# A change to a kernel

A Trainium2 kernel in raw Bass. Each change is traced through the code before it is run; then its result is given, and at the end why.

## The inputs

From the reference program:

~~~python
kernel_name = 'mk_decoder_postln_d2_seqx_r8_f597c8'
~~~

The reference program's inputs, by name, type and shape:

~~~text
x: float32 [32, 128, 128]
ctx_1024: float32 [32, 128, 128]
L0_attn_Wq: float32 [128, 2048]
L0_attn_Wk: float32 [128, 2048]
L0_attn_Wv: float32 [128, 2048]
L0_attn_Wo: float32 [2048, 128]
L0_attn_omega: float32 [16, 32]
L0_attn_mu_raw: float32 [16]
L0_attn_sigma_raw: float32 [16]
L0_attn_eta_raw: float32 [16]
L0_attn_gamma_raw: float32 [16]
L0_attn_tau: float32 [16]
L0_attn_nu_raw: float32 [16]
L0_xattn_igate_w: float32 [8, 384]
L0_xattn_igate_b: float32 [8]
L0_xattn_fgate_w: float32 [8, 384]
L0_xattn_fgate_b: float32 [8]
L0_xattn_ln_scale: float32 [128]
L0_ffn_gate_w: float32 [128, 8]
L0_ffn_gate_b: float32 [8]
L0_ffn_sh_w1: float32 [128, 512]
L0_ffn_sh_b1: float32 [512]
L0_ffn_sh_w2: float32 [512, 128]
L0_ffn_sh_b2: float32 [128]
L0_ffn_ew1: float32 [8, 128, 512]
L0_ffn_eb1: float32 [8, 512]
L0_ffn_ew2: float32 [8, 512, 128]
L0_ffn_eb2: float32 [8, 128]
L1_attn_Wqt: float32 [128, 32]
L1_attn_Wkt: float32 [128, 32]
L1_attn_Wqs: float32 [128, 96]
L1_attn_Wks: float32 [128, 96]
L1_attn_Wv: float32 [128, 128]
L1_attn_Wout: float32 [128, 128]
L1_attn_bout: float32 [128]
L1_attn_w_sigma: float32 [1]
L1_xattn_W: float32 [128, 256]
L1_xattn_b: float32 [128]
L1_ffn_gate_w: float32 [8, 128]
L1_ffn_lb_bias: float32 [8]
L1_ffn_expert_gate_w: float32 [8, 64, 128]
L1_ffn_expert_up_w: float32 [8, 64, 128]
L1_ffn_expert_down_w: float32 [8, 128, 64]
L1_ffn_shared_gate_w: float32 [128, 128]
L1_ffn_shared_up_w: float32 [128, 128]
L1_ffn_shared_down_w: float32 [128, 128]
~~~

## The kernel

This version passes the check below. Parts that the changes do not touch are left out, as marked.

~~~python
import math
from contextlib import ExitStack
import concourse.bass as bass
from concourse import mybir
B, N, D = 32, 128, 128
GB = 4
G = B // GB
W = GB * N
H0, DH0 = 16, 64
H1, DH1 = 8, 16
E0, I0 = 8, 512
CH = I0 // 128
# ... lines 13 to 15 left out
QUADS, SLOTS = 4, H2 // 4
# ... lines 17 to 21 left out
def tally(g, ahead, per, k):
    return g * per + (ahead * per + k)
def decoder(nc, a, out, x5_scratch, x5T_scratch):
# ... lines 25 to 28 left out
    with ExitStack() as ctx:
        def sb(name, *shape, dtype=fp32):
            return ctx.enter_context(nc.sbuf_tensor(name, list(shape), dtype))
        def sem(name):
            return ctx.enter_context(nc.semaphore(name))
        bank = [ctx.enter_context(nc.psum_tensor(f"bank{i}", [128, W], fp32)) for i in range(8)]
        def rows(ap, d=D):
            return ap[:, 0:GB * d].rearrange("p (b d) -> p b d", b=GB)
        work = sb("work", 128, 24 * W)
        wk = [work[:, i * W:(i + 1) * W] for i in range(24)]
        streamed = ("x_row", "x_T", "ctx_row", "ctx_T")
        phase2 = ("w_g1", "w_u1", "w_d1", "sel2")
        res = {name: sb("sb_" + name, *a[name].shape) for name in a
# ... lines 42 to 48 left out
        ident, dist, mask_ij, mask_ji, tramp, cols = (res[k] for k in
# ... lines 50 to 74 left out
        x_row, x_T, ctx_T = sb("x_row", 128, GB, D), sb("x_T", 128, W), sb("ctx_T", 128, W)
        v1 = sb("v1", 128, GB, H1, DH1 + 1)
        act_row = [sb(f"act_row{i}", 128, GB, D) for i in range(2)]
        act_T, seq_T = sb("act_T", 128, W), sb("seq_T", 128, W)
        row_x = sb("row_x", 128, GB, D)
        resid_x, resid_a = rows(wk[21]), rows(wk[22])
        hid = [sb(f"hid{c}", 128, W)[:] for c in range(CH)]
        moe_bias, acc = sb("moe_bias", 128, GB, D), sb("acc", 128, GB, D)
        class Norm:
            def __init__(self, name, like=None):
                if like is None:
                    self.st, self.mv = sb(name + "_st", 128, GB, 6), sb(name + "_mv", 128, GB, 2)
                    self.ln, self.rstd = sb(name + "_ln", 128, GB), sb(name + "_rstd", 128, GB)
                else:
                    self.st, self.mv, self.ln, self.rstd = like.st, like.mv, like.ln, like.rstd
                self.stats, self.ready, self.out = sem(name + "_stats"), sem(name + "_ready"), sem(name + "_out")
        norm_x, norm_t = Norm("norm_x"), Norm("norm_t")
        nrm = sb("nrm", 128, 2, 8)
        norm_rows = sb("norm_rows", 128, 2, N)
        negmax = sb("negmax", 128, 2, GB)
        esum = sb("esum", 128, 4, GB)
        rsum = sb("rsum", 128, 2, GB)
        gate = [wk[6 + i][0:8, :] for i in range(6)]
        aT, eM = sb("aT", 128, GB, H1), sb("eM", 128, GB, H1)
# ... lines 99 to 109 stand in the diff
        sel = sb("sel", 128, GB, E1)
        logit1, sel1 = sb("logit1", 128, G, GB, E1), sb("sel1", 128, G + 1, GB, E1)
        router_sum = sb("router_sum", 128, 2, E1)
        wmean = sb("wmean", 8, 4)
        selT, sel2b = sb("selT", 8, W, dtype=bf16), sb("sel2b", 8, PAIRS, 128, dtype=bf16)
        wmean_row = sb("wmean_row", 128, PAIRS)
        loaded, loaded_first, tables, par_a, par_v = (sem(n) for n in (
            "loaded", "loaded_first", "tables", "par_a", "par_v"))
        in_x, in_ctx = sem("in_x"), sem("in_ctx")
        chain_v, chain_a = sem("chain_v"), sem("chain_a")
        q_proj, k_proj, v_proj = sem("q_proj"), sem("k_proj"), sem("v_proj")
        q_parts, k_parts, qk_rot = sem("q_parts"), sem("k_parts"), sem("qk_rot")
        squares, norms, norms_sb, diag_done = sem("squares"), sem("norms"), sem("norms_sb"), sem("diag_done")
        norm_sums, norm_sums_sb = sem("norm_sums"), sem("norm_sums_sb")
        v_sb, score, maha, log_done = sem("v_sb"), sem("score"), sem("maha"), sem("log_done")
        logits, exped, prob, prob_T, prob_T_sb = (sem(n) for n in
                                                  ("logits", "exped", "prob", "prob_T", "prob_T_sb"))
        fold, fold_sb, sums_inv, head_out = (sem(n) for n in ("fold", "fold_sb", "sums_inv", "head_out"))
        x_tr, x_T_sb, t_tr, t_T_sb = (sem(n) for n in ("x_tr", "x_T_sb", "t_tr", "t_T_sb"))
        attn_out, ctx_read, v2_clear = sem("attn_out"), sem("ctx_read"), sem("v2_clear")
        bias_ps, bias_in, half_down = sem("bias_ps"), sem("bias_in"), sem("half_down")
        gates, gate_v, gate_a, gate_rows, gate_T, gate_aT, gate_eM = (sem(n) for n in (
            "gates", "gate_v", "gate_a", "gate_rows", "gate_T", "gate_aT", "gate_eM"))
        gate_max, gate_tot = sem("gate_max"), sem("gate_tot")
        mx_bc, arg_done, dmat, ctx_masked, qk1, c_done, num = (sem(n) for n in (
            "mx_bc", "arg_done", "dmat", "ctx_masked", "qk1", "c_done", "num"))
        rt_logit, rt_v, rt_a, rt_w, rt_wT, rt_wT_sb, xb_done = (sem(n) for n in (
            "rt_logit", "rt_v", "rt_a", "rt_w", "rt_wT", "rt_wT_sb", "xb_done"))
        up, gelu, down, moe_acc = sem("up"), sem("gelu"), sem("down"), sem("moe_acc")
# ... lines 139 to 144 stand in the diff
        in2_all = 16 * (len(phase2) + 4)
        tot, sums_done, in2, selT_ps, selT_sb = (sem(n) for n in ("tot", "sums_done", "in2", "selT_ps", "selT_sb"))
        gup, silu, h_done, y4, out_done = (sem(n) for n in ("gup", "silu", "h_done", "y4", "out_done"))
        norm_f = Norm("norm_f", norm_t)
        block = ctx.enter_context(nc.Block())
        def expert(k):
            return k + 1 if k < E0 else 0
# ... lines 152 to 156 left out
        def _(sp):
            for name in for_tables:
                sp.dma_start(res[name][:], a[name]).then_inc(loaded_first, 16)
            for name in rest:
                sp.dma_start(res[name][:], a[name]).then_inc(loaded, 16)
# ... lines 162 to 170 left out
            with sp.Fori(0, G - 1) as g:
# ... lines 172 to 174 left out
                sp.dma_start(x5_scratch[bass.ds(g, 1)].rearrange("g p n -> (g p) n"),
                             act_row[0][:].rearrange("p b d -> p (b d)")).then_inc(stored, 16)
# ... lines 177 to 179 left out
            sp.wait_ge(attn_out, G)
# ... lines 181 to 187 left out
            sp.dma_start(x5_all[:, g], act_row[0][:].rearrange("p b d -> p (b d)")).then_inc(in2, 16)
            with sp.Fori(0, G) as g:
                sp.wait_ge(norm_f.out, g + 2)
                sp.dma_start(out[bass.ds(g, 1)].rearrange("g b t d -> t (g b) d"),
                             act_row[0][:]).then_inc(out_done, 16)
            sp.wait_ge(out_done, 16 * G + 16)
        @block.vector
        def _(dve):
            v = nc.vector
            count = [0]
            def link(ins):
                count[0] += 1
                ins.then_inc(chain_v, 1)
                dve.wait_ge(chain_v, count[0])
# ... lines 202 to 302 left out
            def attn0_slot(s, g, d):
                n = lambda k: tally(g, d, H0, k)
                h = s - 5
                if 0 <= h < H0:
# ... lines 307 to 309 left out
                    v.reciprocal(rsum[:, h % 2, :], esum[:, h % 4, :]).then_inc(sums_inv, 1)
# ... lines 311 to 378 left out
            def xattn(g, d):
# ... lines 380 to 407 left out
                link(v.reciprocal(rden[:], den[:]))
                hr = act_row[1][:].rearrange("p b (h d) -> p b h d", h=H1)
                for i in range(2):
                    last = v.tensor_tensor(hr[:, 2 * i:2 * i + 2], nv[i][:, :, :, 0:DH1],
                                           rden[:, 2 * i:2 * i + 2].unsqueeze(3).broadcast_to([128, 2, H1, DH1]),
                                           ALU.mult)
                link(last)
                norm(norm_x, g, 1, act_row[1], resid_x, ahead=d)
                dve.wait_ge(norm_x.out, tally(g, d, LNS, 2))
                link(v.tensor_tensor(resid_x, resid_x, res["ln_scale"][:].unsqueeze(1).broadcast_to([128, GB, D]),
                                     ALU.mult))
                link(v.tensor_tensor(resid_x, resid_x, row_x[:], ALU.add))
                norm(norm_x, g, 2, resid_x, act_row[1], ahead=d)
            def context_sum():
                v.tensor_reduce(csum[:], rows(ctx_T), X, ALU.add).then_inc(ctx_read, 1)
            pr, oh1, oh2, t, ex = (r[:] for r in rt)
            m1, m2, r, ssum, rs = (q[:] for q in r1)
            def router_softmax(g, d):
                dve.wait_ge(rt_logit, tally(g, d, 1, 1))
                link(v.tensor_tensor(pr, bank[7][:, 0:32].rearrange("p (b e) -> p b e", b=GB),
# ... lines 428 to 435 stand in the diff
                top2(pr, oh1, oh2, m1, m2, t, r)
                link(v.tensor_tensor(ssum, m1, m2, ALU.add))
                link(v.tensor_scalar(ssum, ssum, 1.0e-9, None, ALU.add))
                link(v.reciprocal(rs, ssum))
                link(v.tensor_tensor(oh1, oh1, bc(m1), ALU.mult))
# ... lines 441 to 450 stand in the diff
                if k == 0:
                    dve.wait_ge(bias_in, g + 1)
                else:
                    dve.wait_ge(moe_acc, g * E0S + k)
                if k < E0:
                    for b in range(GB):
                        last = v.scalar_tensor_tensor(acc[:, b], y[:, b], wexp[:, b, k:k + 1],
                                                      (moe_bias if k == 0 else acc)[:, b], ALU.mult, ALU.add)
                else:
                    last = v.tensor_tensor(acc[:], y, acc[:], ALU.add)
                last.then_inc(moe_acc, 1)
            def heads_and_experts(g, d, heads, experts):
# ... lines 463 to 472 stand in the diff
                if experts:
                    add_expert(0, g)
                    add_expert(1, g)
                if heads:
                    attn0_sum(g, d)
                if experts:
                    add_expert(2, g)
                if heads:
                    attn0_norm(g, d)
                if experts:
                    add_expert(3, g)
                if heads:
                    gates_forget(g, d)
                    gates_scan(g, d)
                if experts:
                    add_expert(4, g)
                    add_expert(5, g)
                if heads:
                    gates_columns(g, d)
                if experts:
                    for k in range(6, E0S):
                        add_expert(k, g)
            def experts_norm(g):
# ... lines 496 to 505 stand in the diff
                v.tensor_scalar(q2, bank[0][:], q_scale[:], None, ALU.mult).then_inc(q2_sb, 1)
                def split_max(i):
                    P = m2_parts[i]
                    rest_of = rden2[0:8, :]
                    dve.wait_ge(mx2_T, g * 2 + i + 1)
                    link(v.tensor_copy(P[0:8, :], bank[7][0:8, :]))
                    link(v.tensor_tensor(rest_of, bank[7][0:8, :], P[0:8, :], ALU.subtract))
                    link(v.tensor_copy(P[32:40, :], rest_of))
                    v.tensor_tensor(P[64:72, :], rest_of, P[32:40, :], ALU.subtract).then_inc(mx2_sb, 1)
                for n in range(SLOTS):
                    dve.wait_ge(s2, g * SLOTS + n + 1)
                    for r in range(QUADS):
                        v.tensor_reduce(max2[:, :, n, r], rows(ring2[(4 * n + r) % 6]), X, ALU.max).then_inc(mx2, 1)
# ... lines 519 to 535 stand in the diff
                                bank[3][:, 0:GB * E1].rearrange("p (b e) -> p b e", b=GB),
                                res["lb_bias"][:].unsqueeze(1).broadcast_to([128, GB, E1]),
                                ALU.add).then_inc(rl_v, 1)
            restart()
            heads_and_experts(0, 0, True, False)
# ... lines 541 to 557 stand in the diff
            ex, pr, oh1, oh2, t = half_tiles
            m1, m2, r, ssum, rs = (wk[5][:, i * B:(i + 1) * B] for i in range(5))
            link(v.tensor_scalar(ex, ex, 1.0, None, ALU.add))
            link(v.reciprocal(pr, ex))
# ... lines 562 to 564 left out
            link(v.reciprocal(rs, ssum))
            link(v.tensor_tensor(sel1[:, 0:G].rearrange("p g b e -> p (g b) e"), oh1, oh2, ALU.add))
# ... lines 567 to 570 left out
            v.tensor_reduce(router_sum[:, 0], sel1[:, 0:G].rearrange("p g b e -> p e (g b)"), X, ALU.add)
# ... lines 572 to 576 left out
            link(v.reciprocal(wmean[:, 2:3], wmean[:, 0:1]))
# ... lines 578 to 586 left out
            with dve.Fori(0, G) as g:
                restart()
                for p in range(BLK):
                    dve.wait_ge(silu, g * BLK + p + 1)
                    dve.wait_ge(gup, g * BLK + p + 1)
                    hid = wk[2 + p]
                    if p < PAIRS:
                        link(v.tensor_tensor(hid[:], bank[2 + p % 2][:], wk[p % 2][:], ALU.mult))
                        v.tensor_tensor(hid[:], bank[4 + p % 2][:], hid[:], ALU.mult).then_inc(h_done, 1)
                    else:
                        v.tensor_tensor(hid[:], bank[2 + p % 2][:], wk[p % 2][:], ALU.mult).then_inc(h_done, 1)
                dve.wait_ge(y4, g + 1)
                x5 = x5_all[:, bass.ds(g, 1)].rearrange("p g (b d) -> p (g b) d", b=GB)
                v.tensor_tensor(acc[:], rows(bank[7]), x5, ALU.add).then_inc(sum_read, 1)
# ... lines 601 to 604 left out
        def _(act):
            count = [0]
            def link(ins):
                count[0] += 1
                ins.then_inc(chain_a, 1)
                act.wait_ge(chain_a, count[0])
# ... lines 611 to 613 left out
            def fn(o, i, f, **k):
                return nc.scalar.activation(o, i, f, **k)
# ... lines 616 to 619 left out
            fn(p_abs[:], p_abs[:], ACT.Ln, bias=1.0).then_inc(par_a, 1)
            fn(p_sig[:], par[:, 80:97], ACT.Exp, scale=-1.0).then_inc(par_a, 1)
            act.wait_ge(par_v, 2)
            link(fn(dec_inv[:], dec[:], ACT.Exp, scale=-1.0))
            fn(dec[:], dec[:], ACT.Exp).then_inc(par_a, 1)
            act.wait_ge(par_v, 3)
            link(fn(bias_t[:], bias_t[:], ACT.Ln))
            fn(wgt[:], bias_t[:], ACT.Exp, scale=-1.0).then_inc(par_a, 1)
            act.wait_ge(par_v, 4)
            fn(sinT[:], red, ACT.Sin).then_inc(par_a, 1)
            act.wait_ge(par_v, 5)
            fn(cosT[:], turns, ACT.Sin).then_inc(par_a, 1)
            act.preload_act_table_set("natural_log_exp_and_others")
            for c in range(4):
                act.wait_ge(fold, c + 1)
                fn(vo[:, 4 * c:4 * c + 4].rearrange("p h d -> p (h d)"), bank[c][:], ACT.Copy).then_inc(fold_sb, 1)
            def norm(n, g, i, per=LNS, ahead=0):
                act.wait_ge(n.stats, tally(g, ahead, per, i + 1))
                link(fn(n.ln[:], n.mv[:, :, 1], ACT.Ln, bias=res["cols"][:, 5:6]))
                fn(n.rstd[:], n.ln[:], ACT.Exp, scale=-0.5).then_inc(n.ready, 1)
            def t_to_T(g, i, src_bank):
                act.wait_ge(t_tr, g * LNS + i + 1)
                fn(seq_T[:], src_bank[:], ACT.Copy).then_inc(t_T_sb, 1)
            def attn0_slot(s, g, d):
                n = lambda k: tally(g, d, H0, k)
                def square(h):
                    act.wait_ge(qk_rot, tally(g, d, 2 * H0, 2 * h + 2))
                    fn(wk[8][:], wk[4 + h % 2][:], ACT.Square)
                    fn(wk[9][:], wk[6 + h % 2][:], ACT.Square).then_inc(squares, 1)
# ... lines 649 to 663 left out
                if 0 <= h < H0:
# ... lines 665 to 667 left out
                    fn(wk[16 + h % 3][:], bank[2][:], ACT.Copy).then_inc(v_sb, 1)
                h = s - 6
                if 0 <= h < H0:
# ... lines 671 to 673 left out
                    fn(wk[19 + h % 2][:], bank[prob_T_bank(h)][:], ACT.Copy).then_inc(prob_T_sb, 1)
                h = s - 1
                if 0 <= h < H0:
                    act.wait_ge(norm_sums, n(h + 1))
                    fn(norm_rows[:].rearrange("p t n -> p (t n)"), bank[3][:, 0:2 * N], ACT.Copy).then_inc(norm_sums_sb, 1)
                    act.wait_ge(norms, n(h + 1))
                    fn(nrm[:, h % 2, :].rearrange("p (r t) -> p t r", t=2),
                       bank[3][:, 2 * N:4 * N].rearrange("p (t r w) -> p t r w", t=2, r=4)[:, :, :, 0],
                       ACT.Copy).then_inc(norms_sb, 1)
                h = s - 2
                if 0 <= h < H0:
                    act.wait_ge(maha, n(h + 1))
                    fn(bank[4 + h % 2][:], bank[4 + h % 2][:], ACT.Ln, bias=1.0).then_inc(log_done, 1)
            def attn0_norm(g, d):
# ... lines 688 to 690 left out
                fn(seq_T[:], bank[1][:], ACT.Copy).then_inc(x_T_sb, 1)
            def gates_forget(g, d):
                act.wait_ge(gate_v, tally(g, d, 1, 1))
                link(fn(gate[1][:], gate[0][:], ACT.Exp))
                fn(gate[1][:], gate[1][:], ACT.Ln, bias=res["cols"][0:8, 6:7]).then_inc(gate_a, 1)
            def gates_total(g, d):
                act.wait_ge(gate_T, tally(g, d, 1, 1))
                fn(eM[:].rearrange("p b h -> p (b h)"), bank[0][:, 0:GB * H1], ACT.Exp, scale=-1.0).then_inc(gate_eM, 1)
            def xattn(g, d):
                for h in range(H1):
                    act.wait_ge(arg_done, tally(g, d, H1, h + 1))
                    fn(wk[h % 2][:], wk[h % 2][:], ACT.Exp).then_inc(dmat, 1)
# ... lines 703 to 705 left out
                fn(act_T[:], bank[6][:], ACT.Copy).then_inc(x_T_sb, 1)
            def gelus(j, g, last=False):
                k = j // 2
                for c in (2 * (j % 2), 2 * (j % 2) + 1):
# ... lines 710 to 712 left out
                    fn(hid[c], bank[3 + c % 2][:], ACT.Gelu_apprx_tanh,
                       bias=res["b_up"][:, expert(k), c:c + 1]).then_inc(gelu, 1)
                if last:
                    act.preload_act_table_set("natural_log_exp_and_others")
            def heads_and_experts(g, d, heads, experts):
# ... lines 718 to 729 stand in the diff
                    if experts:
                        gelus(s - DRAIN, g, heads and s < H0 + 4)
                if experts:
                    gelus(5, g)
                    gelus(6, g, heads)
                if heads:
                    attn0_norm(g, d)
                if experts:
                    gelus(7, g)
                    gelus(8, g)
                    gelus(9, g, heads)
                if heads:
                    gates_forget(g, d)
                if experts:
                    for j in (10, 11, 12, 13):
                        gelus(j, g, heads and j == 13)
                if heads:
                    gates_total(g, d)
# ... lines 748 to 754 stand in the diff
                    fn(k2[n], bank[1][:], ACT.Copy, scale=slot_mask[:, n:n + 1]).then_inc(k2_masked, 1)
                act.wait_ge(qkv2, g * 3 + 3)
                act.wait_ge(v2_clear, g + 1)
                for b in range(GB):
                    v_spread = v2[:, b].rearrange("p (r n) w -> p r (n w)", r=QUADS)
                    for n in range(SLOTS):
                        last = fn(v_spread[:, :, 40 * n:40 * n + DH2],
# ... lines 762 to 767 stand in the diff
                        act.wait_ge(o2, g * SLOTS + n - 1)
# ... lines 769 to 774 stand in the diff
                t_to_T(g, 2, bank[2])
# ... lines 776 to 791 stand in the diff
            fn(selT[:], bank[6][0:8, :], ACT.Copy).then_inc(selT_sb, 1)
            with act.Fori(0, G) as g:
                restart()
                for p in range(BLK):
                    if p == PAIRS:
                        act.wait_ge(selT_ps, g + 2)
                        fn(selT[:], bank[6][0:8, :], ACT.Copy).then_inc(selT_sb, 1)
# ... lines 799 to 801 left out
                    fn(wk[p % 2][:], bank[p % 2][:], ACT.Silu).then_inc(silu, 1)
# ... lines 803 to 805 left out
        def _(pool):
# ... lines 807 to 810 left out
            def attn0_slot(s, g, d):
# ... lines 812 to 818 left out
                if 0 <= h < H0:
# ... lines 820 to 822 left out
                    q.tensor_tensor(rows(wk[(22, 10)[h % 2]]), ident[:].unsqueeze(1).broadcast_to([128, GB, N]),
                                    nrm[:, h % 2, 4:8].unsqueeze(2).broadcast_to([128, GB, N]),
# ... lines 825 to 829 left out
                if 0 <= h < H0:
                    pool.wait_ge(sums_inv, n(h + 1))
                    P = rows(wk[13 + h % 3])
                    q.tensor_tensor(P, P, rsum[:, h % 2, :].unsqueeze(2).broadcast_to([128, GB, N]),
                                    ALU.mult).then_inc(prob, 1)
            def xattn(g, d):
                pool.wait_ge(in_ctx, tally(g, d, 32, 32))
                pool.wait_ge(attn_out, tally(g, d, 1, 1))
                for h in range(H1):
                    if h >= 2:
                        pool.wait_ge(qk1, tally(g, d, H1, h - 1))
                    q.tensor_tensor(wk[2 + h % 2][:], ctx_T[:], head_mask1[:, h:h + 1].broadcast_to([128, W]),
                                    ALU.mult).then_inc(ctx_masked, 1)
                pool.wait_ge(norm_x.out, tally(g, d, LNS, 3))
                q.tensor_tensor(moe_bias[:], act_row[1][:],
                                res["b_sh"][:].unsqueeze(1).broadcast_to([128, GB, D]), ALU.add).then_inc(xb_done, 1)
                pool.wait_ge(xb_done, tally(g, d, 2, 1))
# ... lines 847 to 857 stand in the diff
            load_x(0)
            for s in range(H0 + 5):
                attn0_slot(s, 0, 0)
# ... lines 861 to 863 left out
            with pool.Fori(0, G - 1) as g:
# ... lines 865 to 869 left out
                attn1_and_tail(g)
            attn1_and_tail(G - 1)
            pool.wait_ge(sums_done, 1)
            with pool.Fori(0, G + 1) as g:
# ... lines 874 to 876 left out
        def _(pe):
            def mm(o, l, r, start=True, stop=True):
                return nc.tensor.matmul(o, l, r, start=start, stop=stop, skip_group_check=True)
            def transposes(dst, src, sem_out):
                for b in range(GB):
                    last = nc.tensor.transpose(rows(dst)[:, b], src[:, b], ident[:])
# ... lines 883 to 890 left out
            def queries_of(h, g, d):
                if h > 0:
                    pe.wait_ge(q_parts, tally(g, d, H0, h))
                mm(bank[0][:], res["wq0"][:, h], x_T[:]).then_inc(q_proj, 1)
            def keys_of(h, g, d):
                if h > 0:
                    pe.wait_ge(k_parts, tally(g, d, H0, h))
                mm(bank[1][:], res["wk0"][:, h], x_T[:]).then_inc(k_proj, 1)
# ... lines 899 to 939 left out
            def add_head(h, g, d):
# ... lines 941 to 943 left out
                for b in range(GB):
                    last = mm(rows(bank[7])[:, b], rows(wk[19 + h % 2])[:, b], rows(wk[16 + h % 3])[:, b],
                              start=h == 0 and b == 0, stop=h == H0 - 1)
                last.then_inc(head_out, 1)
            def experts_up(j, g, d, heads):
                k, e = j // 2, expert(j // 2)
                for c in (2 * (j % 2), 2 * (j % 2) + 1):
                    if j > 0:
                        pe.wait_ge(gelu, g * E0S * CH + 2 * (j - 1) + c % 2 + 1)
                    elif heads and c == 0:
                        pe.wait_ge(norms_sb, tally(g, d, H0, H0))
                    elif heads:
                        pe.wait_ge(logits, tally(g, d, H0, H0 - 1))
                    mm(bank[3 + c % 2][:], res["w_up"][:, e, c * 128:c * 128 + 128], act_T[:]).then_inc(up, 1)
            def experts_down(j, g, d, heads):
# ... lines 959 to 961 left out
                if j == 0 and heads:
                    pe.wait_ge(prob_T_sb, tally(g, d, H0, H0 - 5))
                for c in (2 * (j % 2), 2 * (j % 2) + 1):
                    pe.wait_ge(gelu, g * E0S * CH + k * CH + c + 1)
                    for b in range(GB):
# ... lines 967 to 981 stand in the diff
                    if experts and j < HALVES:
                        experts_up(j, g, d, heads)
# ... lines 984 to 995 stand in the diff
                    if heads and s == H0 + 6:
                        gates_of_context(g, d)
                    if heads and 0 <= s - 2 < H0:
                        norms_of(s - 2, g, d)
                    if heads and 0 <= s - 5 < H0:
                        values_of(s - 5, g, d)
                    if heads and 0 <= s - 7 < H0 - 1:
                        add_head(s - 7, g, d)
                    if heads and 0 <= s - 2 < H0:
                        scores_of(s - 2, g, d)
                    if heads and 0 <= s - 6 < H0:
                        transpose_probs(s - 6, g, d)
                    if heads and 0 <= s - 1 < H0:
                        norm_sums_of(s - 1, g, d)
                    if heads and s - 7 == H0 - 1:
# ... lines 1011 to 1015 left out
                if heads:
                    attn0_T(g, d)
                half_expert(8)
                if heads:
# ... lines 1020 to 1038 left out
            def gates_of_tokens(g, d):
                pe.wait_ge(x_T_sb, tally(g, d, 2, 1))
                mm(bank[0][0:40, :], gw[:, 0], seq_T[:], start=False).then_inc(gates, 1)
# ... lines 1042 to 1051 left out
            def xattn(g, d):
# ... lines 1053 to 1055 left out
                for s in range(H1 + 2):
                    if s < H1:
# ... lines 1058 to 1061 left out
                        mm(bank[4 + s % 2][:], sel24[:, s], m_parts[:]).then_inc(mx_bc, 1)
# ... lines 1063 to 1067 left out
                        for b in range(GB):
                            last = mm(rows(bank[6 + s % 2])[:, b], rows(wk[2 + s % 2])[:, b], rows(seq_T)[:, b],
# ... lines 1070 to 1072 left out
                    if h >= 0:
                        pe.wait_ge(c_done, n1(h + 1))
                        for b in range(GB):
                            last = mm(nv[b // 2][:, b % 2, h, :], rows(wk[4 + h % 2])[:, b], v1[:, b, h, :],
                                      start=h == 0 and b % 2 == 0)
                        last.then_inc(num, 1)
                pe.wait_ge(norm_x.out, tally(g, d, LNS, 3))
                transposes(bank[6], act_row[1], x_tr)
                pe.wait_ge(x_T_sb, tally(g, d, 2, 2))
# ... lines 1082 to 1088 stand in the diff
                mm(bank[1][:], res["wk2"][:], seq_T[:]).then_inc(qkv2, 1)
                mm(bank[0][:], res["wq2"][:], seq_T[:]).then_inc(qkv2, 1)
                for b in range(GB):
                    last = mm(rows(bank[2])[:, b], rows(seq_T)[:, b], res["wv2"][:], start=b == 0)
                last.then_inc(qkv2, 1)
                def scores2(n):
                    pe.wait_ge(k2_masked, g * SLOTS + n + 1)
                    if n == 0:
                        pe.wait_ge(q2_sb, g + 1)
                    if n == 1:
                        pe.wait_ge(k2_masked, g * SLOTS + SLOTS)
# ... lines 1100 to 1102 left out
                    for b in range(GB):
                        for r in range(QUADS):
                            rr = slice(32 * r, 32 * r + 32)
                            last = mm(rows(ring2[(4 * n + r) % 6])[:, b], rows(q2[rr])[:, b], rows(k2[n][rr])[:, b],
                                      start=b == 0)
                    last.then_inc(s2, 1)
                def turn_max(i):
                    pe.wait_ge(mx2, g * H2 + 8 * i + 8)
                    if i == 0:
                        pe.wait_ge(rt_v, logits_read)
                    if i == 1:
                        pe.wait_ge(mx2_sb, g * 2 + 1)
                    for b in range(GB):
                        last = nc.tensor.transpose(rows(bank[7][0:8])[:, b],
                                                   max2[:, b, 2 * i:2 * i + 2].rearrange("p n r -> p (n r)"), ident[:])
                    last.then_inc(mx2_T, 1)
                def scores2_T(n):
# ... lines 1120 to 1123 left out
                    for r in range(QUADS):
                        mm(ring2[(16 + 4 * n + r) % 6][:], sel24[:, (n % 2) * 4 + r], m2_parts[n // 2][:], stop=False)
                    for b in range(GB):
                        for r in range(QUADS):
                            rr = slice(32 * r, 32 * r + 32)
                            last = mm(rows(ring2[(16 + 4 * n + r) % 6])[:, b], rows(k2[n][rr])[:, b], rows(q2[rr])[:, b],
                                      start=False)
                    last.then_inc(sT2, 1)
                def heads2(n):
                    pe.wait_ge(p2, g * H2 + 4 * n + 4)
# ... lines 1134 to 1141 stand in the diff
                                      rows(prob2[(4 * n + r) % 8])[:, b], start=n == 0 and b == 0, stop=n == SLOTS - 1)
                    last.then_inc(o2, 1)
                scores2(0)
                scores2(1)
# ... lines 1146 to 1151 left out
                heads2(0)
                scores2_T(2)
                heads2(1)
# ... lines 1155 to 1167 stand in the diff
                for b in range(GB):
                    last = mm(rows(bank[1])[:, b], rows(seq_T)[:, b], res["w1x"][:], start=False)
                last.then_inc(y3, 1)
                pe.wait_ge(norm_t.out, g * LNS + 3)
                transposes(bank[2], act_row[0], t_tr)
                pe.wait_ge(t_T_sb, g * LNS + 3)
                for b in range(GB):
                    last = mm(bank[3][:, b * E1:b * E1 + E1], rows(seq_T)[:, b], res["gw1"][:], start=b == 0)
                last.then_inc(rl_logit, 1)
# ... lines 1177 to 1189 stand in the diff
            pe.wait_ge(in2, in2_all)
            pe.wait_ge(norm_f.out, 1)
            for p in range(PAIRS):
                last = mm(bank[0][:, p:p + 1], late["sel2"][:, p], wmean[:, 3:4], start=p == 0)
            last.then_inc(mean_rows, 1)
            def transpose_choices(k):
                pe.wait_ge(sel_here, k)
                for b in range(GB):
                    last = nc.tensor.transpose(bank[6][0:8, b * N:b * N + N], sel[:, b], ident[:])
                last.then_inc(selT_ps, 1)
            transpose_choices(1)
            with pe.Fori(0, G) as g:
                x5T = x5T_all[:, bass.ds(g, 1)].rearrange("p g n -> p (g n)")
                for s in range(BLK + 1):
                    p = s
                    if p < BLK:
# ... lines 1206 to 1209 left out
                        mm(bank[p % 2][:], late["w_g1"][:, p], x5T).then_inc(gate_proj, 1)
                        last = mm(bank[2 + p % 2][:], late["w_u1"][:, p], x5T)
                        if p < PAIRS:
                            pe.wait_ge(selT_sb, g + 1)
                            last = mm(bank[4 + p % 2][:], sel2b[:, p], selT[:])
# ... lines 1215 to 1224 left out
def layouts(inp):
# ... lines 1226 to 1236 left out
    def heads(w, parts):
# ... lines 1238 to 1253 left out
    a = dict(
        x_row=pad(row_groups(f["x"])), x_T=pad(T_groups(f["x"])),
        ctx_row=row_groups(f["ctx_1024"]), ctx_T=T_groups(f["ctx_1024"]),
        ident=np.eye(128, dtype=f32),
# ... lines 1258 to 1281 left out
        ones2=c(np.broadcast_to(np.arange(32) // DH2 == np.arange(SLOTS)[:, None], (128, SLOTS, 32)).astype(f32)),
# ... lines 1283 to 1308 left out
~~~

## The check

Each version is built for the chip and then run in the instruction-level simulator with its race detector on. The run must end, and the outputs must be finite and agree with the reference within bounds. A version can fail by a data race, a semaphore race, a deadlock, NaN or inf, wrong values, a read of memory that it has not written, or a refusal by the build. The simulator fills memory that was never written with NaN and refuses most reads of bytes that still belong to an earlier tile.

## Change 1, to the kernel above

~~~diff
--- before.py
+++ after.py
@@ -99,11 +99,12 @@
         den, rden = sb("den", 128, GB, H1), sb("rden", 128, GB, H1)
         rt = [sb(f"rt{i}", 128, GB, E0) for i in range(5)]
         r1 = [sb(f"r1{i}", 128, GB) for i in range(5)]
-        wexp, wexpT = sb("wexp", 128, GB, E0), wk[20][0:8, :]
+        wexp, wexpT = sb("wexp", 128, GB, E0), hid[0][0:8, :]
         v2 = work[:, 18 * W:22 * W].rearrange("p (b h w) -> p b h w", b=GB, h=H2)
         max2 = sb("max2", 128, GB, SLOTS, QUADS)
         m2_parts = [m_parts, sb("m2_parts", 72, W, dtype=bf16)]
-        q2, k2, ctx2, rden2 = wk[0], [wk[1], wk[2], wk[3], wk[16]], wk[10], wk[17]
+        q2, k2, ctx2, rden2 = wk[0], [wk[1], wk[2], wk[3], wk[16]], hid[1], wk[17]
+        with_bout, with_xb = hid[2], hid[3]
         prob2 = [wk[i] for i in (4, 5, 6, 7, 8, 9, 14, 15)]
         ring2 = [bank[i] for i in (3, 4, 5, 0, 1, 2)]
         csum, cbc = sb("csum", 128, GB), rows(wk[11])
@@ -139,6 +140,7 @@
         qkv2, q2_sb, v2_sb, k2_masked, s2, mx2, mx2_T, mx2_sb, sT2, p2, o2 = (sem(n) for n in (
             "qkv2", "q2_sb", "v2_sb", "k2_masked", "s2", "mx2", "mx2_T", "mx2_sb", "sT2", "p2", "o2"))
         o2_T, y2, y3, ctx_mean = (sem(n) for n in ("o2_T", "y2", "y3", "ctx_mean"))
+        sums2, sums2_inv = sem("sums2"), sem("sums2_inv")
         rl_logit, rl_v, rl_a, stored = (sem(n) for n in ("rl_logit", "rl_v", "rl_a", "stored"))
         sel_here, mean_rows, sum_read = sem("sel_here"), sem("mean_rows"), sem("sum_read")
         in_bias, gate_proj = sem("in_bias"), sem("gate_proj")
@@ -428,8 +430,8 @@
                                      res["gate_b0"][:].unsqueeze(1).broadcast_to([128, GB, E0]), ALU.add))
                 link(v.tensor_reduce(m1, pr, X, ALU.max))
                 v.tensor_tensor(t, pr, bc(m1), ALU.subtract).then_inc(rt_v, 1)
-            def router_choice(g):
-                dve.wait_ge(rt_a, g + 1)
+            def router_choice(g, d):
+                dve.wait_ge(rt_a, tally(g, d, 1, 1))
                 link(v.tensor_reduce(ssum, ex, X, ALU.add))
                 link(v.reciprocal(rs, ssum))
                 link(v.tensor_tensor(pr, ex, bc(rs), ALU.mult))
@@ -441,10 +443,10 @@
                 link(v.tensor_tensor(oh2, oh2, bc(m2), ALU.mult))
                 link(v.tensor_tensor(oh1, oh1, oh2, ALU.add))
                 v.tensor_tensor(wexp[:], oh1, bc(rs), ALU.mult).then_inc(rt_w, 1)
-            def router_bias(g):
-                dve.wait_ge(bias_ps, g + 1)
-                dve.wait_ge(xb_done, g * 2 + 2)
-                v.tensor_tensor(moe_bias[:], rows(bank[6]), moe_bias[:], ALU.add).then_inc(bias_in, 1)
+            def router_bias(g, d):
+                dve.wait_ge(bias_ps, tally(g, d, 1, 1))
+                dve.wait_ge(xb_done, tally(g, d, 2, 2))
+                v.tensor_tensor(moe_bias[:], rows(bank[5]), moe_bias[:], ALU.add).then_inc(bias_in, 1)
             def add_expert(k, g):
                 dve.wait_ge(half_down, g * HALVES + 2 * k + 2)
                 y = rows(bank[6])
@@ -463,10 +465,6 @@
                 for s in range(DRAIN):
                     if heads:
                         attn0_slot(s, g, d)
-                    if experts and s == 1:
-                        router_choice(g)
-                    if experts and s == 4:
-                        router_bias(g)
                 for s in range(DRAIN, H0 + 5):
                     if heads:
                         attn0_slot(s, g, d)
@@ -496,10 +494,10 @@
                 dve.wait_ge(moe_acc, g * E0S + E0S)
                 dve.wait_ge(stored, g * 32 + 16)
                 norm(norm_t, g, 0, acc, act_row[0])
-            def attn1_and_tail(g, xb_count):
+            def attn1(g, more):
                 v.tensor_scalar(cbc[:], csum[:].unsqueeze(2).broadcast_to([128, GB, N]), 1.0 / N, None,
                                 ALU.mult).then_inc(ctx_mean, 1)
-                if g is not G - 1:
+                if more:
                     dve.wait_ge(ctx_mean, g + 1)
                     context_sum()
                 dve.wait_ge(qkv2, g * 3 + 2)
@@ -519,17 +517,23 @@
                     if n == 2:
                         split_max(0)
                 split_max(1)
+                if more:
+                    router_choice(g, 1)
                 dve.wait_ge(o2, g * SLOTS + SLOTS)
-                link(v.reciprocal(rden2, bank[7][:]))
+                dve.wait_ge(sums2_inv, g + 1)
                 v.tensor_tensor(ctx2, bank[6][:], rden2, ALU.mult).then_inc(o2_T, 1)
+            def tail(g, more):
                 dve.wait_ge(y2, g + 1)
                 dve.wait_ge(in_bias, g * 2 + 1)
-                link(v.tensor_tensor(acc[:], rows(bank[3]), rows(wk[12]), ALU.add))
-                dve.wait_ge(xb_done, xb_count)
+                link(v.tensor_tensor(acc[:], rows(bank[3]), rows(with_bout), ALU.add))
+                if more:
+                    dve.wait_ge(xb_done, g * 2 + 4)
                 norm(norm_t, g, 1, acc, act_row[1])
+                if more:
+                    router_bias(g, 1)
                 dve.wait_ge(y3, g + 1)
                 dve.wait_ge(in_bias, g * 2 + 2)
-                link(v.tensor_tensor(acc[:], rows(bank[1]), rows(wk[13]), ALU.add))
+                link(v.tensor_tensor(acc[:], rows(bank[1]), rows(with_xb), ALU.add))
                 norm(norm_t, g, 2, acc, act_row[0])
                 dve.wait_ge(rl_logit, g + 1)
                 v.tensor_tensor(logit1[:, bass.ds(g, 1)].rearrange("p g b e -> p (g b) e"),
@@ -541,17 +545,21 @@
             xattn(0, 0)
             context_sum()
             router_softmax(0, 0)
+            router_choice(0, 0)
+            router_bias(0, 0)
             with dve.Fori(0, G - 1) as g:
                 restart()
                 heads_and_experts(g, 1, True, True)
                 xattn(g, 1)
                 experts_norm(g)
                 router_softmax(g, 1)
-                attn1_and_tail(g, g * 2 + 4)
+                attn1(g, True)
+                tail(g, True)
             restart()
             heads_and_experts(G - 1, 1, False, True)
             experts_norm(G - 1)
-            attn1_and_tail(G - 1, 2 * G)
+            attn1(G - 1, False)
+            tail(G - 1, False)
             restart()
             dve.wait_ge(rl_a, 1)
             half_tiles = [work[:, i * B * E1:(i + 1) * B * E1].rearrange("p (b e) -> p b e", b=B) for i in range(5)]
@@ -718,12 +726,6 @@
                 for s in range(DRAIN):
                     if heads:
                         attn0_slot(s, g, d)
-                    if experts and s == 0:
-                        act.wait_ge(rt_v, g + 1)
-                        fn(rt[4][:], rt[3][:], ACT.Exp).then_inc(rt_a, 1)
-                    if experts and s == 2:
-                        act.wait_ge(rt_wT, g + 1)
-                        fn(wexpT, bank[6][0:8, :], ACT.Copy).then_inc(rt_wT_sb, 1)
                 for s in range(DRAIN, H0 + 6):
                     if heads:
                         attn0_slot(s, g, d)
@@ -748,7 +750,13 @@
                 if experts:
                     for j in range(14, HALVES):
                         gelus(j, g, j == HALVES - 1)
-            def attn1_and_tail(g):
+            def router_exp(g, d):
+                act.wait_ge(rt_v, tally(g, d, 1, 1))
+                fn(rt[4][:], rt[3][:], ACT.Exp).then_inc(rt_a, 1)
+            def choices(g, d):
+                act.wait_ge(rt_wT, tally(g, d, 1, 1))
+                fn(wexpT, bank[4][0:8, :], ACT.Copy).then_inc(rt_wT_sb, 1)
+            def attn1(g, more):
                 t_to_T(g, 0, bank[3])
                 act.wait_ge(qkv2, g * 3 + 1)
                 for n in range(SLOTS):
@@ -762,6 +770,8 @@
                                   bank[2][:, b * D:b * D + D].rearrange("p (r n w) -> p r n w", r=QUADS, n=SLOTS)[:, :, n],
                                   ACT.Copy)
                 last.then_inc(v2_sb, 1)
+                if more:
+                    router_exp(g, 1)
                 for n in range(SLOTS):
                     act.wait_ge(sT2, g * SLOTS + n + 1)
                     if n >= 2:
@@ -769,6 +779,11 @@
                     for r in range(QUADS):
                         k = 4 * n + r
                         fn(prob2[k % 8], ring2[(16 + k) % 6][:], ACT.Exp).then_inc(p2, 1)
+                act.wait_ge(sums2, g + 1)
+                link(fn(rden2, bank[7][:], ACT.Ln))
+                fn(rden2, rden2, ACT.Exp, scale=-1.0).then_inc(sums2_inv, 1)
+                if more:
+                    choices(g, 1)
                 norm(norm_t, g, 1)
                 t_to_T(g, 1, bank[0])
                 norm(norm_t, g, 2)
@@ -776,16 +791,18 @@
             restart()
             heads_and_experts(0, 0, True, False)
             xattn(0, 0)
+            router_exp(0, 0)
+            choices(0, 0)
             with act.Fori(0, G - 1) as g:
                 restart()
                 heads_and_experts(g, 1, True, True)
                 xattn(g, 1)
                 norm(norm_t, g, 0)
-                attn1_and_tail(g)
+                attn1(g, True)
             restart()
             heads_and_experts(G - 1, 1, False, True)
             norm(norm_t, G - 1, 0)
-            attn1_and_tail(G - 1)
+            attn1(G - 1, False)
             act.wait_ge(rl_v, G)
             fn(work[:, 0:B * E1], logit1[:].rearrange("p g b e -> p (g b e)"), ACT.Exp, scale=-1.0).then_inc(rl_a, 1)
             act.wait_ge(selT_ps, 1)
@@ -847,11 +864,11 @@
                 q.tensor_tensor(moe_bias[:], moe_bias[:], act_row[1][:], ALU.add).then_inc(xb_done, 1)
             def attn1_and_tail(g):
                 pool.wait_ge(norm_t.out, g * LNS + 1)
-                q.tensor_tensor(rows(wk[12]), act_row[0][:], res["bout"][:].unsqueeze(1).broadcast_to([128, GB, D]),
+                q.tensor_tensor(rows(with_bout), act_row[0][:], res["bout"][:].unsqueeze(1).broadcast_to([128, GB, D]),
                                 ALU.add).then_inc(in_bias, 1)
                 q.memset(work[:, 18 * W:22 * W], 0.0).then_inc(v2_clear, 1)
                 pool.wait_ge(norm_t.out, g * LNS + 2)
-                q.tensor_tensor(rows(wk[13]), act_row[1][:], res["xb"][:].unsqueeze(1).broadcast_to([128, GB, D]),
+                q.tensor_tensor(rows(with_xb), act_row[1][:], res["xb"][:].unsqueeze(1).broadcast_to([128, GB, D]),
                                 ALU.add).then_inc(in_bias, 1)
             pool.wait_ge(loaded_first, 16 * len(for_tables))
             pool.wait_ge(loaded, 16 * len(rest))
@@ -967,15 +984,15 @@
                         last = mm(rows(bank[6])[:, b], rows(hid[c])[:, b], res["w_down"][:, e, c],
                                   start=b == 0 and c == 0, stop=c == CH - 1)
                 last.then_inc(half_down, 1)
-            def choices_T(g):
-                pe.wait_ge(rt_w, g + 1)
-                for b in range(GB):
-                    last = nc.tensor.transpose(bank[6][0:8, b * N:b * N + N], wexp[:, b], ident[:])
+            def choices_T(g, d):
+                pe.wait_ge(rt_w, tally(g, d, 1, 1))
+                for b in range(GB):
+                    last = nc.tensor.transpose(bank[4][0:8, b * N:b * N + N], wexp[:, b], ident[:])
                 last.then_inc(rt_wT, 1)
-            def choice_bias(g):
-                pe.wait_ge(rt_wT_sb, g + 1)
-                for b in range(GB):
-                    last = mm(rows(bank[6])[:, b], wexpT[:, b * N:b * N + N], res["b_down"][:], start=b == 0)
+            def choice_bias(g, d):
+                pe.wait_ge(rt_wT_sb, tally(g, d, 1, 1))
+                for b in range(GB):
+                    last = mm(rows(bank[5])[:, b], wexpT[:, b * N:b * N + N], res["b_down"][:], start=b == 0)
                 last.then_inc(bias_ps, 1)
             def heads_and_experts(g, d, heads, experts):
                 def half_expert(j):
@@ -984,12 +1001,10 @@
                     if experts and j > 0:
                         experts_down(j - 1, g, d, heads)
                 for s in range(H0 + 7):
-                    if experts and s == 2:
-                        choices_T(g)
-                    if experts and s == 4:
-                        choice_bias(g)
-                    if experts and s == 6:
+                    if experts and s == 3:
                         pe.wait_ge(bias_in, g + 1)
+                        if not heads:
+                            pe.wait_ge(rl_v, g)
                     if heads and s < H0:
                         queries_of(s, g, d)
                         keys_of(s, g, d)
@@ -1082,7 +1097,7 @@
                 for b in range(GB):
                     last = mm(bank[7][:, b * E0:b * E0 + E0], rows(act_T)[:, b], res["gw0"][:], start=b == 0)
                 last.then_inc(rt_logit, 1)
-            def attn1_and_tail(g, logits_read):
+            def attn1_and_tail(g, logits_read, more):
                 pe.wait_ge(norm_t.out, g * LNS + 1)
                 transposes(bank[3], act_row[0], t_tr)
                 pe.wait_ge(t_T_sb, g * LNS + 1)
@@ -1134,8 +1149,10 @@
                     if n == 0:
                         pe.wait_ge(mx2_sb, g * 2 + 2)
                     for r in range(QUADS):
-                        mm(bank[7][32 * r:32 * r + 32, :], res["ones2"][:, n], prob2[(4 * n + r) % 8], start=n == 0,
-                           stop=n == SLOTS - 1)
+                        last = mm(bank[7][32 * r:32 * r + 32, :], res["ones2"][:, n], prob2[(4 * n + r) % 8],
+                                  start=n == 0, stop=n == SLOTS - 1)
+                    if n == SLOTS - 1:
+                        last.then_inc(sums2, 1)
                     for b in range(GB):
                         for r in range(QUADS):
                             last = mm(rows(bank[6][32 * r:32 * r + 32])[:, b], v2[:, b, 4 * r + n],
@@ -1155,13 +1172,17 @@
                 scores2_T(3)
                 heads2(2)
                 heads2(3)
+                if more:
+                    choices_T(g, 1)
                 pe.wait_ge(o2_T, g + 1)
                 for b in range(GB):
-                    last = mm(rows(bank[3])[:, b], rows(wk[10])[:, b], res["wout2"][:], start=b == 0)
+                    last = mm(rows(bank[3])[:, b], rows(ctx2)[:, b], res["wout2"][:], start=b == 0)
                 last.then_inc(y2, 1)
                 pe.wait_ge(ctx_mean, g + 1)
                 for b in range(GB):
                     mm(rows(bank[1])[:, b], cbc[:, b], res["w2x"][:], start=b == 0, stop=False)
+                if more:
+                    choice_bias(g, 1)
                 pe.wait_ge(norm_t.out, g * LNS + 2)
                 transposes(bank[0], act_row[1], t_tr)
                 pe.wait_ge(t_T_sb, g * LNS + 2)
@@ -1177,13 +1198,15 @@
             pe.wait_ge(in_x, 32)
             heads_and_experts(0, 0, True, False)
             xattn(0, 0)
+            choices_T(0, 0)
+            choice_bias(0, 0)
             with pe.Fori(0, G - 1) as g:
                 pe.wait_ge(in_x, g * 32 + 64)
                 heads_and_experts(g, 1, True, True)
                 xattn(g, 1)
-                attn1_and_tail(g, g + 2)
+                attn1_and_tail(g, g + 2, True)
             heads_and_experts(G - 1, 1, False, True)
-            attn1_and_tail(G - 1, G)
+            attn1_and_tail(G - 1, G, False)
             pe.wait_ge(sums_done, 1)
             mm(bank[0][0:8, 0:1], router_sum[:, 0], ones_col)
             mm(bank[0][0:8, 1:2], router_sum[:, 1], ones_col, start=False).then_inc(tot, 1)
~~~

### Trace

**Step 1, the hunks in order.**
- Allocations: `wexpT` goes from wk[20] to `hid[0][0:8, :]`, `ctx2` from wk[10] to `hid[1]`, and `with_bout`/`with_xb` (before wk[12]/wk[13]) to `hid[2]`/`hid[3]`.
- Semaphores `sums2` and `sums2_inv` are new.
- DVE: `router_choice` and `router_bias` take `d`. The bias is read from bank[5] instead of bank[6]. Both calls leave `heads_and_experts`.
- DVE `attn1`/`tail`: the reciprocal is replaced by a wait on `sums2_inv`. `router_choice(g, 1)` comes after `split_max(1)`, and `router_bias(g, 1)` after norm 1. The `xb_done` wait applies only under `more`. Prologue calls use (0, 0).
- ACT: the router exp and the choices copy (bank[4]) move into `attn1`. Ln and Exp produce `rden2`.
- Pool: two destinations are renamed.
- PE: `choices_T` uses bank[4] and `choice_bias` bank[5], both moved into the tail. `bias_in` is waited at s == 3, with `rl_v` if there are no heads. `sums2` is incremented.

**Step 2, counts.** `tally(g, 1, 1, 1)` is g + 2 and `tally(0, 0, 1, 1)` is 1. `router_softmax(0, 0)` brings `rt_v` to 1, and iteration g brings it to g + 2. The waits on `rt_a`, `rt_w`, `rt_wT`, `rt_wT_sb` and `bias_ps` use the same sequence, one increment each. `bias_in` is 1 after the prologue and g + 2 after iteration g. Iteration g waits for g + 1, and the last group (g = 7) waits for 8, which iteration 6 supplies. `rl_v` has 7 increments by then, and `pe.wait_ge(rl_v, g)` asks for 7. `xb_done`: `tally(g, 1, 2, 2)` = 2g + 4, equal to the wait before norm 1.

**Step 3, can the new order hang?** For g = 0:
- ACT finishes `v2_sb`, then waits `rt_v` >= 2, which DVE gave in `router_softmax` before `attn1`.
- DVE's `router_choice` follows `split_max(1)`, so the PE's wait on `mx2_sb` in `heads2(0)` does not depend on the router. Its `rt_a` comes before ACT's exp loop.
- PE runs `heads2(3)`, incrementing `sums2` and `o2`, then waits `rt_w`, which DVE gives before its `o2` wait.
- ACT passes `sums2`, gives `sums2_inv`, then waits `rt_wT`, which PE has issued. DVE gives `o2_T`, PE gives `y2`.
- `choice_bias` waits `rt_wT_sb`, and ACT gives it before `norm(norm_t, g, 1)`. DVE's norm 1 needs ACT's `ready`, which follows DVE's own `stats` without any further step of DVE. `router_bias` finds `bias_ps`.

The cycle does not close. In the prologue the order is softmax, exp, choice, transpose, copy, bias, each engine reaching its call after xattn.

**Step 4, bank[4] at `choices_T(g, 1)`.** ring2 is banks 3, 4, 5, 0, 1, 2. The last transposed scores have k = 12 to 15: (16 + k) % 6 = 4, 5, 0, 1, so banks 1, 2, 3, 4. ACT still reads bank[4] at k = 15. `heads2(3)` waits `p2` for g*H2 + 16, so that read has completed before the transposes. Bank[5] is last used at k = 10 (26 % 6 = 2), covered by the same wait. In the prologue the banks served `mx_bc`; DVE consumed those before `rt_w`.

**Step 5, who overwrites banks 4 and 5 next?** ACT's copy out of bank[4] signals `rt_wT_sb`, which PE waits for in `choice_bias`, so any later PE write is ordered. Bank[5] is read by DVE in `router_bias`. `scores_of(s - 2)` appears to follow the `bank[4 + h % 2]` of ACT's Ln: head 0 at s = 2 takes bank[4], head 1 at s = 3 takes bank[5]. The `bias_in` wait stands at the start of s = 3. The body of `scores_of` is left out, so the printed lines show no earlier bank[5] access. `experts_up` uses banks 3 and 4 only.

**Step 6, what did the removed PE waits order?** Formerly `bias_in` of a group also placed PE after DVE's preceding tail. Now it is signalled before DVE reads router logits in bank[3]. With heads, `norm_sums_of(0)` at s = 1 depends on squares, which follow `qk_rot` for the new group; ordinary experts also wait `norms_sb`. Without heads `experts_up(0)` writes bank[3] directly, and the new `rl_v` wait covers that. Bank[6]'s last reader is the ctx2 multiply, ordered by `o2_T`; bank[1] is ordered by `norm_t.out` at 3.

**Step 7, hid[0] and hid[1].** Expert g's down matmuls precede `choices_T` on PE, and ACT writes hid[0] only after `rt_wT`; the skill's page on TensorE says matmuls complete in program order. The DVE write to hid[1] follows `o2`. The next gelu waits for `up`, issued after `choice_bias` and the wout2 matmuls. All 512 columns of the eight rows are written before the read.

**Step 8, hid[2] and hid[3].** Pool writes them after `norm_t.out` g*LNS + 1, itself after `moe_acc` of all experts and hence every `half_down`. DVE reads each after `in_bias`, in linked adds ahead of norm 1 and norm 2 stats. ACT waits for those stats before it reaches the next group's gelus. The local name `hid` in DVE's last loop does not touch `with_bout`, an outer name. The `rows()` helper accepts these, since `hid` holds access patterns.

**Step 9, rden2.** DVE used `rden2[0:8]` as scratch in `split_max`; its `mx2_sb` is waited by PE in `heads2(0)`, before `sums2`. ACT's Ln links to Exp, and DVE waits `sums2_inv`. ACT reading bank[7] while PE writes bank[6] is no collision. The sum is complete: n == 3, r == 3 is the last write to bank[7], and completion is in order. Each of the 32 rows in a quadrant receives its slot's ones, so Ln sees a positive sum, and exp(-ln s) is 1/s. The log/exp set is preloaded by the last gelu.

**Step 10, router data kept early.** `wexp` and `moe_bias` for g + 1 are written after `experts_norm(g)`, so group g's uses are over. The `wexp` write is not linked, yet `add_expert(0)` waits `bias_in`, reached through `rt_w`, PE, ACT, PE and DVE. Dropping the last `xb_done` wait loses nothing: DVE already waited for 16 in iteration 6. `restart()` bodies are unseen; the added ACT link is waited immediately.

**Step 11, weighing.** No fault was found. The riskiest access is DVE's bank[5] read against next-group scores, closed by `pe.wait_ge(bias_in, g + 1)` at s == 3, with the left-out head functions as residual doubt. The forecast is a pass.

Verdict before the run: it passes the check (chance of passing: 85 in 100).

### Result

The version passed the check. It also gave the right result on a Trainium2 chip.

## Why change 1 passed

A near version failed with a data race:

~~~text
PsumBankConflict: PSUM bank conflict (core 0): DVE READ(bank3) and the earlier PE WRITE(bank3) both use PSUM bank 3, partitions 0-31, and nothing orders them: the earlier instruction is PE instruction #7155 and engine DVE is only synchronized with PE instructions through #7154.
Prior Instruction I-6342 :  PE Matmult wait:S[bias_in]>=8 out=[dt.float32@bank3_set:[[512, 128], [1, 512]]] in=[dt.float32@act_T_set:[[512, 128], [1, 512]], dt.float32@sb_w_up_set+512:[[4608, 128], [1, 128]]] start_tensor_calc=True stop_tensor_calc=True tile_size=(128, 128) tile_position=(0, 0)  update:S[up]++1
[cut]
~~~

From that version to this one:

~~~diff
--- before.py
+++ after.py
@@ -1004,4 +1004,6 @@
                     if experts and s == 3:
                         pe.wait_ge(bias_in, g + 1)
+                        if not heads:
+                            pe.wait_ge(rl_v, g)
                     if heads and s < H0:
                         queries_of(s, g, d)
~~~

The place that could break most easily is PSUM bank 3 when the last group starts. Before the change, PE waited for that group's `bias_in`, and DVE issued that increment inside `heads_and_experts`, after the previous group's whole tail, including its read of the router logits in bank 3. The change moves `router_bias(g, 1)` to before that read, so `bias_in` >= 8 no longer proves the read is done. Group G - 1 = 7 has no heads, so `experts_up` at j = 0 adds no wait of its own, and its `mm(bank[3 + c % 2]...)` writes bank 3.

`if not heads: pe.wait_ge(rl_v, g)` closes it. `rl_v` is incremented by the DVE instruction that reads `bank[3][:, 0:GB * E1]`, and 7 increments exist after groups 0 to 6.

The near version lacks exactly that wait. Its message names a PE matmul with `wait:S[bias_in]>=8`, reading `act_T_set` and `sb_w_up_set`, against a DVE read of bank 3, with DVE synchronized only through the instruction before it. That DVE read is likely the logits read. The PSUM page of the Trainium skill makes one bank and quadrant used by two engines at once an error. In groups with heads, the printed `norms_sb` wait precedes the first expert write.

The trace in hindsight. The forecast was right. Step 6 decided it: it saw that `bias_in` is now signalled before DVE reads bank 3, and that the `rl_v` wait covers the group without heads. One clause of step 10 is loose: Pool's own writes of `moe_bias` for g + 1 wait only for `norm_x.out` in `xattn(g, 1)`, not for `experts_norm(g)`; only DVE's `router_bias` write follows that. Its conclusion stands, because `add_expert(0, g)`, the last reader, comes before `xattn` on DVE. The counts recompute: `rl_v` 7, `bias_in` 8, `xb_done` 16, last ring reads in banks 1, 2, 3, 4, bank 5 last at k = 10. Step 11 ranked bank 5 as the riskiest access, while the near run failed on bank 3. Step 5 rested on the left-out `scores_of`, step 6 on the left-out `norm_sums_of`, and step 10 on `restart()`; the pass settles these doubts for the simulator, and the chip run gave the right result.

To carry over. When a signal that another engine waits on is moved earlier in its producer's stream, list every later read or write that the old wait also covered, such as a PSUM bank read, and find what else orders each, or add a wait as `rl_v` here, especially on the path where optional work and its waits are absent.
